# A change to a kernel

A Trainium2 kernel in Tile for eight cores. Each change is traced through the code before it is run; then its result is given, and at the end why.

## The reference

~~~python
import numpy as np
import jax
import jax.numpy as jnp
def _softmax(x, axis=-1):
    return jax.nn.softmax(x, axis=axis)
def _gelu(x):
    return jax.nn.gelu(x, approximate=True)
def _silu(x):
    return jax.nn.silu(x)
def _sigmoid(x):
    return jax.nn.sigmoid(x)
def _layernorm(x, axis=-1, eps=1e-05):
    m = jnp.mean(x, axis=axis, keepdims=True)
    v = jnp.var(x, axis=axis, keepdims=True)
    return (x - m) / jnp.sqrt(v + eps)
def _scatter_add(tgt, idx, src, axis=0):
    return tgt.at[idx].add(src)
def _segment_sum(src, seg, n):
    return jax.ops.segment_sum(src, seg, n)
kernel_name = 'mk_macaron_d1_jaxref_r8_4dd77e'
def setup_float32(seed: int=0):
    np.random.seed(seed)
    _w = jnp.asarray
    def _L0_attn_setup():
        import jax, jax.numpy as jnp
        import numpy as np
        from math import sqrt
        HEADS = 16
        MODEL_DIM = 128
        DIM_PER_HEAD = MODEL_DIM // HEADS
        MAX_REL_POS = 32
        ROPE_BASE = 10000.0
        NEG_INF = -1e+18
        def _rope_cos_sin(seq_len, dim):
            inv_freq = 1.0 / ROPE_BASE ** (jnp.arange(0, dim, 2, dtype=jnp.float32) / dim)
            t = jnp.arange(seq_len, dtype=jnp.float32)
            ang = jnp.outer(t, inv_freq)
            return (jnp.cos(ang), jnp.sin(ang))
        def _apply_rotary_interleave(x, cos, sin):
            B, H, L, D = x.shape
            x_ = x.reshape(B, H, L, D // 2, 2)
            xe, xo = (x_[..., 0], x_[..., 1])
            c = cos[None, None, :, :]
            s = sin[None, None, :, :]
            oe = xe * c - xo * s
            oo = xe * s + xo * c
            return jnp.stack([oe, oo], axis=-1).reshape(B, H, L, D)
        key = jax.random.key(0)
        ks = jax.random.split(key, 6)
        B, L = (2, 128)
        scale = 0.02
        x = jax.random.normal(ks[0], (B, L, MODEL_DIM), dtype=jnp.float32)
        w_q = jax.random.normal(ks[1], (MODEL_DIM, MODEL_DIM), dtype=jnp.float32) * scale
        w_k = jax.random.normal(ks[2], (MODEL_DIM, MODEL_DIM), dtype=jnp.float32) * scale
        w_v = jax.random.normal(ks[3], (MODEL_DIM, MODEL_DIM), dtype=jnp.float32) * scale
        w_o = jax.random.normal(ks[4], (MODEL_DIM, MODEL_DIM), dtype=jnp.float32) * scale
        rel_emb = jax.random.normal(ks[5], (2 * MAX_REL_POS + 1, DIM_PER_HEAD), dtype=jnp.float32) * scale
        return {'x': x, 'w_q': w_q, 'w_k': w_k, 'w_v': w_v, 'w_o': w_o, 'rel_emb': rel_emb}
    _L0_attn_in = _L0_attn_setup()
    def _L0_ffn_setup():
        import jax, jax.numpy as jnp
        import numpy as np
        NUM_EXPERTS = 8
        HIDDEN = 128
        FFN = 512
        BATCH = 2
        SEQ = 256
        key = jax.random.key(0)
        k_x, k_g, k_u, k_d = jax.random.split(key, 4)
        scale_in = 1.0 / np.sqrt(HIDDEN)
        scale_mid = 1.0 / np.sqrt(FFN)
        return {'hidden_states': jax.random.normal(k_x, (BATCH, SEQ, HIDDEN), dtype=jnp.float32), 'Wg': jax.random.normal(k_g, (NUM_EXPERTS, HIDDEN, FFN), dtype=jnp.float32) * scale_in, 'Wu': jax.random.normal(k_u, (NUM_EXPERTS, HIDDEN, FFN), dtype=jnp.float32) * scale_in, 'Wd': jax.random.normal(k_d, (NUM_EXPERTS, FFN, HIDDEN), dtype=jnp.float32) * scale_mid}
    _L0_ffn_in = _L0_ffn_setup()
    _d = {'L0_attn_x': _L0_attn_in['x'], 'L0_attn_w_q': _L0_attn_in['w_q'], 'L0_attn_w_k': _L0_attn_in['w_k'], 'L0_attn_w_v': _L0_attn_in['w_v'], 'L0_attn_w_o': _L0_attn_in['w_o'], 'L0_attn_rel_emb': _L0_attn_in['rel_emb'], 'L0_ffn_Wg': _L0_ffn_in['Wg'], 'L0_ffn_Wu': _L0_ffn_in['Wu'], 'L0_ffn_Wd': _L0_ffn_in['Wd']}
    _x0 = _d['L0_attn_x']
    _d['L0_attn_x'] = jax.random.normal(jax.random.fold_in(jax.random.key(0), 1), (8, 512, 128), dtype=_x0.dtype)
    del _x0
    return _d
def reference_float32(L0_attn_x, L0_attn_w_q, L0_attn_w_k, L0_attn_w_v, L0_attn_w_o, L0_attn_rel_emb, L0_ffn_Wg, L0_ffn_Wu, L0_ffn_Wd):
    def _L0_attn_ref(x, w_q, w_k, w_v, w_o, rel_emb):
        import jax, jax.numpy as jnp
        import numpy as np
        from math import sqrt
        HEADS = 16
        MODEL_DIM = 128
        DIM_PER_HEAD = MODEL_DIM // HEADS
        MAX_REL_POS = 32
        ROPE_BASE = 10000.0
        NEG_INF = -1e+18
        def _rope_cos_sin(seq_len, dim):
            inv_freq = 1.0 / ROPE_BASE ** (jnp.arange(0, dim, 2, dtype=jnp.float32) / dim)
            t = jnp.arange(seq_len, dtype=jnp.float32)
            ang = jnp.outer(t, inv_freq)
            return (jnp.cos(ang), jnp.sin(ang))
        def _apply_rotary_interleave(x, cos, sin):
            B, H, L, D = x.shape
            x_ = x.reshape(B, H, L, D // 2, 2)
            xe, xo = (x_[..., 0], x_[..., 1])
            c = cos[None, None, :, :]
            s = sin[None, None, :, :]
            oe = xe * c - xo * s
            oo = xe * s + xo * c
            return jnp.stack([oe, oo], axis=-1).reshape(B, H, L, D)
        B, L, _ = x.shape
        def shape(t):
            return t.reshape(B, L, HEADS, DIM_PER_HEAD).transpose(0, 2, 1, 3)
        q = shape(x @ w_q.T)
        k = shape(x @ w_k.T)
        v = shape(x @ w_v.T)
        cos, sin = _rope_cos_sin(L, DIM_PER_HEAD)
        q = _apply_rotary_interleave(q, cos, sin)
        k = _apply_rotary_interleave(k, cos, sin)
        q = q / sqrt(DIM_PER_HEAD)
        scores = jnp.einsum('bhqd,bhkd->bhqk', q, k)
        pos = jnp.arange(L)
        rel_idx = jnp.clip(pos[None, :] - pos[:, None], -MAX_REL_POS, MAX_REL_POS) + MAX_REL_POS
        rel = rel_emb[rel_idx]
        scores = scores + jnp.einsum('bhqd,qkd->bhqk', q, rel)
        causal = jnp.tril(jnp.ones((L, L), dtype=bool))
        scores = jnp.where(causal[None, None], scores, NEG_INF)
        attn = jax.nn.softmax(scores, axis=-1)
        ctx = jnp.einsum('bhqk,bhkd->bhqd', attn, v)
        ctx = ctx + jnp.einsum('bhqk,qkd->bhqd', attn, rel)
        out = ctx.transpose(0, 2, 1, 3).reshape(B, L, MODEL_DIM) @ w_o.T
        return out
    def _L0_ffn_ref(hidden_states, Wg, Wu, Wd):
        import jax, jax.numpy as jnp
        import numpy as np
        NUM_EXPERTS = 8
        HIDDEN = 128
        FFN = 512
        BATCH = 2
        SEQ = 256
        B, S, H = hidden_states.shape
        x = hidden_states.reshape(-1, H)
        def expert_step(acc, w):
            wg, wu, wd = w
            h = jax.nn.silu(x @ wg) * (x @ wu)
            return (acc + h @ wd, None)
        acc, _ = jax.lax.scan(expert_step, jnp.zeros_like(x), (Wg, Wu, Wd))
        return acc.reshape(B, S, H)
    x = L0_attn_x
    x = x + 0.5 * _L0_ffn_ref(_layernorm(x, axis=-1), L0_ffn_Wg, L0_ffn_Wu, L0_ffn_Wd)
    x = x + _L0_attn_ref(_layernorm(x, axis=-1), L0_attn_w_q, L0_attn_w_k, L0_attn_w_v, L0_attn_w_o, L0_attn_rel_emb)
    x = x + 0.5 * _L0_ffn_ref(_layernorm(x, axis=-1), L0_ffn_Wg, L0_ffn_Wu, L0_ffn_Wd)
    return x
_drawn_inputs = setup_float32
def setup_float32(seed=0):
    import zlib
    import numpy as np
    out = dict(_drawn_inputs(seed))
    spreads = {}
    factors = {'L0_attn_w_q': 8.0,
     'L0_attn_w_k': 8.0,
     'L0_attn_w_v': 8.0,
     'L0_attn_w_o': 8.0,
     'L0_attn_rel_emb': 8.0}
    for name, (base, spread) in spreads.items():
        noise = np.random.default_rng([zlib.crc32(name.encode()), seed]).standard_normal(out[name].shape)
        drawn = base * np.exp(spread * noise) if base else spread * noise
        out[name] = jnp.asarray(drawn.astype(out[name].dtype))
    for name, factor in factors.items():
        out[name] = (out[name] * factor).astype(out[name].dtype)
    return out
def setup_inputs():
    return {k: jnp.asarray(v).astype(jnp.bfloat16) for k, v in setup_float32(0).items()}
def reference(**inputs):
    out = reference_float32(**{k: v.astype(jnp.float32) for k, v in inputs.items()})
    return jax.tree.map(lambda v: v.astype(jnp.bfloat16), out)
~~~

## The kernel

This version passes the check below.

~~~python
import numpy as np
import ml_dtypes
import concourse.bass as bass
from concourse import mybir
ACT = mybir.ActivationFunctionType
ALU = mybir.AluOpType
BF = mybir.dt.bfloat16
F32 = mybir.dt.float32
I32 = mybir.dt.int32
L, C, H, D, E, F = 512, 128, 16, 8, 8, 512
NB = L // 128
HL = L // 2
def input_shard_spec():
    return {"L0_attn_x": (("core_a", "core_b", "hbm"), None, None)}
def _bf(a):
    return np.ascontiguousarray(a).astype(ml_dtypes.bfloat16)
def _consts():
    p = np.arange(128)
    d, j4, c4, h16 = p % 8, (p // 8) % 4, p // 32, p // 8
    inv = 1.0 / 10000.0 ** (np.arange(0, D, 2) / D)
    iv = inv[d // 2]
    angk = np.arange(L)[None, :] * iv[:, None]
    trigk = np.stack([np.cos(angk), np.sin(angk)], 1)
    qc = np.arange(128)
    pos = 16 * (qc // 4)[None, :] + 4 * c4[:, None] + (qc % 4)[None, :]
    angq = pos * iv[:, None]
    trigq = np.stack([np.cos(angq), np.sin(angq)], 1)
    trig = np.concatenate([trigq.reshape(128, 256), trigk.reshape(128, 1024)], 1)
    m4 = (j4[:, None] == np.arange(4)[None, :]) * 1.0
    sel = np.zeros((128, 4, 32))
    for c in range(4):
        for q in range(4):
            for dd in range(8):
                sel[32 * c + 8 * q + dd, c, dd] = 1.0
    bsel = np.zeros((128, 128))
    for i in range(4):
        bsel[32 * i + 8, 32 * i:32 * i + 32] = 1.0
    a1 = np.zeros((128, 64))
    for j in range(32):
        a1[32 - j, j] += 1.0
        a1[0, j] -= 1.0
        a1[j + 1, 32 + j] += 1.0
        a1[0, 32 + j] -= 1.0
    same_d = d[:, None] == d[None, :]
    repk = np.stack([same_d & (h16[:, None] == (4 * g + j4)[None, :]) for g in range(4)], 1) * 1.0
    repq = np.stack([same_d & (c4[:, None] == c4[None, :]) & (j4[:, None] == j) for j in range(4)], 1) * 1.0
    cb = np.concatenate([sel.reshape(128, 128), bsel, a1, repk.reshape(128, 512), repq.reshape(128, 512)], 1)
    return _bf(np.eye(128)), _bf(cb), m4.astype(np.float32), trig.astype(np.float32)
def kernel(tc, ins, outs):
    nc = tc.nc
    PE, DVE, SC, GP, SP = nc.tensor, nc.vector, nc.scalar, nc.gpsimd, nc.sync
    id_np, cb_np, cf_np, trig_np = _consts()
    id_d = nc.inline_tensor(id_np, name="cst_id")
    cb_d = nc.inline_tensor(cb_np, name="cst_bf")
    cf_d = nc.inline_tensor(cf_np, name="cst_f32")
    trig_d = nc.inline_tensor(trig_np, name="cst_trig")
    x_d = ins["L0_attn_x"]
    out_d = outs[0]
    WR = 272
    d_r = nc.dram_tensor("scr_r", [128 * WR], BF)
    d_t = nc.dram_tensor("scr_t", [128 * 1280], BF)
    d_j = nc.dram_tensor("scr_j", [256], BF)
    with tc.sbuf_pool(name="cst", bufs=1) as cst, tc.sbuf_pool(name="wrk", bufs=1) as wrk, tc.sbuf_pool(name="rot", bufs=3) as rot, tc.psum_pool(name="ps", bufs=1) as ps:
        x0 = cst.tile([128, NB, C], BF, name="x0")
        ident = cst.tile([128, 128], BF, name="ident")
        wg = cst.tile([128, E, F], BF, name="wg")
        wu = cst.tile([128, E, F], BF, name="wu")
        wd = cst.tile([128, E, 4, C], BF, name="wd")
        cb = cst.tile([128, cb_np.shape[1]], BF, name="cb")
        m4 = cst.tile([128, 4], F32, name="m4")
        trig = cst.tile([128, 1280], F32, name="trig")
        wqkvo = cst.tile([128, 4, C], BF, name="wqkvo")
        rel = cst.tile([33, D], BF, name="rel")
        rel0 = cst.tile([128, D], BF, name="rel0")
        zero = cst.tile([128, 1280], BF, name="zero")
        GP.memset(zero[:], 0.0)
        SP.dma_start(out=x0[:], in_=x_d[0].rearrange("(b p) c -> p b c", p=128))
        SC.dma_start(out=ident[:], in_=id_d[:, :])
        def ld(eng, t, nm, e0, e1):
            if nm == "Wd":
                eng.dma_start(out=t[:, e0:e1], in_=ins["L0_ffn_Wd"][e0:e1].rearrange("e (j p) c -> p e j c", p=128))
            else:
                eng.dma_start(out=t[:, e0:e1], in_=ins["L0_ffn_" + nm][e0:e1].rearrange("e p f -> p e f"))
        ld(SP, wg, "Wg", 0, 1)
        ld(SC, wu, "Wu", 0, 1)
        ld(SP, wd, "Wd", 0, 1)
        ld(SC, wu, "Wu", 1, 2)
        for e0, e1 in ((1, 2), (2, 4), (4, 6), (6, 8)):
            ld(SP, wg, "Wg", e0, e1)
            if e0 > 1:
                ld(SP, wu, "Wu", e0, e1)
            ld(SP, wd, "Wd", e0, e1)
            if e0 == 2:
                SP.dma_start(out=rel[:], in_=ins["L0_attn_rel_emb"][0:33, :])
                SP.dma_start(out=cb[:], in_=cb_d[:, :])
                for i, n in enumerate("qkvo"):
                    SP.dma_start(out=wqkvo[:, i, :], in_=ins[f"L0_attn_w_{n}"][:, :])
        SP.dma_start(out=m4[:], in_=cf_d[:, :])
        SP.dma_start(out=rel0[:], in_=ins["L0_attn_rel_emb"][0:1, :].to_broadcast([128, D]))
        SP.dma_start(out=trig[:], in_=trig_d[:, :])
        SP.dma_start(out=d_r[:].rearrange("(p f) -> p f", p=128), in_=zero[:, 0:WR])
        SP.dma_start(out=d_t[:].rearrange("(p f) -> p f", p=128), in_=zero[:])
        sel = cb[:, 0:128].rearrange("p (c r) -> p c r", c=4)
        bsel, a1 = cb[:, 128:256], cb[:, 256:320]
        repk = cb[:, 320:832].rearrange("p (g m) -> p g m", g=4)
        repq = cb[:, 832:1344].rearrange("p (g m) -> p g m", g=4)
        trigq = trig[:, 0:256].rearrange("p (t q) -> p t q", t=2)
        trigk = trig[:, 256:1280].rearrange("p (t l) -> p t l", t=2)
        wT = cst.tile([128, 5, C], BF, name="wT")
        wop = cst.tile([128, 4, C], BF, name="wop")
        rw = cst.tile([128, WR], BF, name="rw")
        tw = cst.tile([128, 1280], BF, name="tw")
        vs = cst.tile([128, NB, H, 32], BF, name="vs")
        warm = cst.tile([128, 8], F32, name="warm")
        GP.memset(warm[:], 0.0)
        mhalf = cst.tile([128, 2], F32, name='mhalf')
        GP.memset(mhalf[:], -0.5)
        SC.activation(warm[:], warm[:], ACT.Silu)
        def s_tile(nm):
            return ps.tile([128, 2, 512], F32, name=nm, tag="s", bufs=3)
        def y_tile(nm, shape=(128, 512), dt=F32):
            return ps.tile(list(shape), dt, name=nm, tag="y", bufs=2)
        def layernorm(xs, b0, nm, xT, tp):
            st = wrk.tile([128, 2, 6], F32, name=f"st{nm}")
            mv = wrk.tile([128, 2, 2], F32, name=f"mv{nm}")
            hv = wrk.tile([128, 2], F32, name=f"hv{nm}")
            tt = wrk.tile([128, 2], F32, name=f"nt{nm}")
            ri = wrk.tile([128, 2], I32, name=f"ri{nm}")
            rs = ri[:].bitcast(F32)
            xh = wrk.tile([128, 2, C], BF, name=f"xh{nm}")
            for b in range(2):
                DVE.bn_stats(out=st[:, b], in_=xs[:, b0 + b])
                DVE.bn_aggr(out=mv[:, b], in_=st[:, b])
            GP.tensor_scalar(hv[:], mv[:, :, 1], 1e-5, None, ALU.add)
            GP.tensor_tensor(rs, hv[:], mhalf[:], ALU.pow)
            for b in range(2):
                DVE.tensor_scalar(xh[:, b], xs[:, b0 + b], mv[:, b, 0:1], rs[:, b:b + 1], ALU.subtract, ALU.mult)
                PE.transpose(tp[:, b * 128:(b + 1) * 128], xh[:, b], ident[:])
            SC.copy(out=xT, in_=tp[:, 0:HL])
        def ffn_stream(xT, y, nm):
            pend = []
            started = [False, False]
            left = [E * 4 * 2] * 2
            def down():
                if not pend:
                    return
                h, e, js, hs = pend.pop()
                for jj, j in enumerate(js):
                    for hi, hf in enumerate(hs):
                        for b in range(2):
                            left[hf] -= 1
                            col = (jj * len(hs) + hi) * HL + b * 128
                            PE.matmul(y[hf][:, b * 128:(b + 1) * 128], lhsT=h[:, col:col + 128], rhs=wd[:, e, j], start=not started[hf], stop=left[hf] < 2, skip_group_check=True)
                            started[hf] = True
            def step(e, js, hs):
                p = s_tile("p" + nm)
                for w, t in ((wg, 0), (wu, 1)):
                    for jj, j in enumerate(js):
                        n = len(hs) * HL
                        PE.matmul(p[:, t, jj * n:(jj + 1) * n], lhsT=w[:, e, j * 128:(j + 1) * 128], rhs=xT[:, hs[0] * HL:hs[0] * HL + n], start=jj == 0, stop=True, skip_group_check=True)
                s = rot.tile([128, 512], BF, name="s" + nm, tag="fs")
                h = rot.tile([128, 512], BF, name="h" + nm, tag="fh")
                SC.activation(s[:], p[:, 0], ACT.Silu)
                DVE.tensor_tensor(h[:], p[:, 1], s[:], ALU.mult)
                down()
                pend.append((h, e, js, hs))
            return step, down
        def prep_weights():
            wps = ps.tile([128, 4, C], BF, name="wps", tag="s", bufs=3)
            for i in range(3):
                PE.transpose(wps[:, i], wqkvo[:, i], ident[:])
            DVE.tensor_scalar(wT[:, 0], wps[:, 0], float(D) ** -0.5, None, ALU.mult)
            DVE.tensor_copy(wT[:, 2], wps[:, 1])
            DVE.tensor_copy(wT[:, 4], wps[:, 2])
            yield
            for k in (0, 2):
                src = wT[:, k].rearrange("p (a t) -> p a t", t=2)
                dst = wT[:, k + 1].rearrange("p (a t) -> p a t", t=2)
                GP.tensor_scalar(dst[:, :, 0], src[:, :, 1], -1.0, None, ALU.mult)
                GP.tensor_copy(dst[:, :, 1], src[:, :, 0])
            wopad = wrk.tile([128, H, 32], BF, name="wopad")
            GP.memset(wopad[:], 0.0)
            GP.tensor_copy(wopad[:, :, 0:D], wqkvo[:, 3].rearrange("p (h d) -> p h d", h=H))
            GP.memset(vs[:], 0.0)
            GP.memset(vs[:, :, :, D:D + 1], 1.0)
            yield
            wps = ps.tile([128, 4, C], BF, name="wps2", tag="s", bufs=3)
            for g in range(4):
                PE.transpose(wps[:, g], wopad[:, 4 * g:4 * g + 4].rearrange("p a b -> p (a b)"), ident[:])
            SC.copy(out=wop[:], in_=wps[:])
            yield
            relrep = wrk.tile([33, 16, D], BF, name="relrep")
            GP.tensor_copy(relrep[:], rel[:].unsqueeze(1).to_broadcast([33, 16, D]))
            pr = s_tile("pr")
            PE.matmul(pr[:, 0, 0:32], lhsT=relrep[:].rearrange("p a b -> p (a b)"), rhs=a1[0:33, 32:64], start=True, stop=True)
            PE.matmul(pr[0:32, 1, 0:D], lhsT=a1[0:33, 0:32], rhs=rel[:], start=True, stop=True)
            xr = wrk.tile([128, 32], BF, name="xr")
            DVE.tensor_copy(xr[:], pr[:, 0, 0:32])
            xj = wrk.tile([32, D], BF, name="xj")
            DVE.tensor_copy(xj[:], pr[0:32, 1, 0:D])
            SP.dma_start(out=d_j[:].rearrange("(j d) -> j d", d=D), in_=xj[:])
            SP.dma_start(out=bass.AP(d_r, 113, [[8 * WR + 1, 16], [WR, 8], [1, 32]]), in_=xr[:])
            SP.dma_start(out=bass.AP(d_t, 0, [[1288, 128], [1, 256]]), in_=bass.AP(d_j, 0, [[0, 128], [1, 256]]))
            SP.dma_start(out=rw[:], in_=d_r[:].rearrange("(p f) -> p f", p=128))
            SP.dma_start(out=tw[:], in_=d_t[:].rearrange("(p f) -> p f", p=128))
            yield
        qbd = [cst.tile([128, 4, 4, 64], BF, name=f"qbd{i}") for i in range(2)]
        qb4 = [cst.tile([128, 4, 4, 64], BF, name=f"qb4{i}") for i in range(2)]
        ktr = cst.tile([128, 4, L], BF, name="ktr")
        x1 = cst.tile([128, NB, C], F32, name="x1")
        x2 = cst.tile([128, NB, C], F32, name="x2")
        xTa = [cst.tile([128, HL], BF, name=f"xTa{i}") for i in range(2)]
        xTc = cst.tile([128, L], BF, name="xTc")
        def prep_attn(hf):
            t0 = hf * HL
            tp = ps.tile([128, 512], BF, name="tpa", tag="s", bufs=3)
            layernorm(x1, 2 * hf, f"n{hf}", xTa[hf][:], tp)
            yield
            xT = xTa[hf]
            xc = xT[:].rearrange("p (n c q) -> p c n q", c=4, q=4)
            pq = s_tile("pq")
            for t in range(2):
                PE.matmul(pq[:, 1, t * HL:(t + 1) * HL], lhsT=wT[:, 2 + t], rhs=xT[:], start=t == 0, stop=True, skip_group_check=True)
            for t in range(2):
                for g in range(4):
                    for c in range(4):
                        PE.matmul(pq[32 * c:32 * c + 32, 0, (t * 4 + g) * 64:(t * 4 + g + 1) * 64], lhsT=wT[:, t, 32 * g:32 * g + 32], rhs=xc[:, c], start=t == 0 and g == 0, stop=True, skip_group_check=True)
            tk = rot.tile([128, 2, HL], F32, name="tk", tag="tk", bufs=2)
            DVE.tensor_tensor(tk[:], pq[:, 1].rearrange("p (t l) -> p t l", t=2), trigk[:, :, t0:t0 + HL], ALU.mult)
            kT = rot.tile([128, HL], BF, name="kT", tag="kT", bufs=2)
            DVE.tensor_tensor(kT[:], tk[:, 0], tk[:, 1], ALU.add)
            tq = rot.tile([128, 2, 4, 64], F32, name="tq", tag="tk", bufs=2)
            for t in range(2):
                DVE.tensor_tensor(tq[:, t], pq[:, 0, t * 256:(t + 1) * 256].rearrange("p (g q) -> p g q", g=4), trigq[:, t, hf * 64:hf * 64 + 64].unsqueeze(1).to_broadcast([128, 4, 64]), ALU.mult)
            qc = rot.tile([128, 4, 64], BF, name="qc", tag="qc", bufs=2)
            DVE.tensor_tensor(qc[:], tq[:, 0], tq[:, 1], ALU.add)
            yield
            for j in range(4):
                DVE.tensor_scalar(qbd[hf][:, j], qc[:], m4[:, j:j + 1], None, ALU.mult)
            pk = s_tile("pk")
            for g in range(4):
                PE.matmul(pk[:, g // 2, (g % 2) * HL:(g % 2 + 1) * HL], lhsT=repk[:, g], rhs=kT[:], start=g % 2 == 0, stop=True, skip_group_check=True)
            SC.copy(out=ktr[:, :, t0:t0 + HL], in_=pk[:].rearrange("p a (g l) -> p (a g) l", g=2))
            yield
            pb = s_tile("pb")
            for j in range(4):
                PE.matmul(pb[:, j // 2, (j % 2) * 256:(j % 2 + 1) * 256], lhsT=repq[:, j], rhs=qc[:].rearrange("p g q -> p (g q)"), start=j % 2 == 0, stop=True, skip_group_check=True)
            DVE.tensor_tensor(
                qb4[hf][:].rearrange("p j g (n q) -> p (j g n) q", q=4),
                pb[:].rearrange("p a (m q) -> p (a m) q", q=4),
                m4[:].unsqueeze(1).to_broadcast([128, 256, 4]),
                ALU.mult,
            )
            yield
            pv = s_tile("pv")
            for b in range(2):
                PE.matmul(pv[:, 0, b * 128:(b + 1) * 128], lhsT=xT[:, b * 128:(b + 1) * 128], rhs=wT[:, 4], start=b == 0, stop=True, skip_group_check=True)
            for b in range(2):
                DVE.tensor_tensor(vs[:, 2 * hf + b, :, 0:D], pv[:, 0, b * 128:(b + 1) * 128].rearrange("p (h d) -> p h d", d=D), rel0[:].unsqueeze(1).to_broadcast([128, H, D]), ALU.add)
            yield
        def scores(qb, kb):
            hf, w = qb // 2, (qb % 2) * 32
            pt = rot.tile([128, 4, H, 32], BF, name="pt", tag="pt", bufs=4)
            bs = range(8) if kb == qb else (range(2) if kb == qb - 1 else ())
            for pr in range(2):
                S = s_tile("S")
                Sv = S[:].rearrange("p c (g j q) -> p c g j q", g=4, j=4)
                for g in range(4):
                    for ci in range(2):
                        c = 2 * pr + ci
                        r = slice(32 * c, 32 * c + 32)
                        PE.matmul(Sv[:, ci, g], lhsT=ktr[r, g, kb * 128:kb * 128 + 128], rhs=qbd[hf][r, :, g, w:w + 32], start=g == 0, stop=g == 3 and not bs, skip_group_check=True)
                for b in bs:
                    c0 = (144 if kb == qb else 16) - 16 * b
                    for ci in range(2):
                        c = 2 * pr + ci
                        r = slice(32 * c, 32 * c + 32)
                        PE.matmul(Sv[:, ci, :, :, 4 * b:4 * b + 4], lhsT=rw[r, c0:c0 + 128], rhs=qb4[hf][r, :, :, w + 4 * b:w + 4 * b + 4].rearrange("p j g q -> p g j q"), start=False, stop=b == bs[-1], skip_group_check=True)
                ph = pt[:, 2 * pr:2 * pr + 2].rearrange("p c h q -> p c (h q)")
                SC.activation(ph, S[:], ACT.Exp)
                if kb == qb:
                    for ci in range(2):
                        c = 2 * pr + ci
                        GP.affine_select(pt[:, c].rearrange("p h (b q) -> p h b q", q=4), pt[:, c].rearrange("p h (b q) -> p h b q", q=4), [[0, 16], [16, 8], [1, 4]], ALU.is_ge, 0.0, base=4 * c, channel_multiplier=-1)
            return pt, bs
        class Query:
            def __init__(self, qb):
                self.qb = qb
                self.ctx = y_tile("ctx", (128, 4, 128))
                self.rb = y_tile("rb", (128, 8, H, 4))
                self.rstart = [True] * 4
            def accumulate(self, kb, pt, bs):
                qb, ctx, rb = self.qb, self.ctx, self.rb
                for g in range(4):
                    for i in range(4):
                        h = 4 * g + i
                        PE.matmul(ctx[32 * i:32 * i + 32, g].rearrange("p (b c q) -> p c b q", c=4, q=4), lhsT=vs[:, kb, h], rhs=pt[:, :, h].rearrange("p c (b q) -> p c b q", q=4), start=kb == 0 and g == 0, stop=False, skip_group_check=True)
                for m in range(len(bs) * 4):
                    b, c = m // 4, m % 4
                    t0 = (4 * m + (0 if kb == qb else 128)) * D
                    PE.matmul(rb[32 * c:32 * c + 32, b], lhsT=tw[:, t0:t0 + 32], rhs=pt[:, c, :, 4 * b:4 * b + 4], start=self.rstart[c], stop=kb == qb, skip_group_check=True)
                    self.rstart[c] = False
            def finish(self):
                qb, ctx, rb = self.qb, self.ctx, self.rb
                mm = rot.tile([128, 8, H, 4], BF, name="mm", tag="mm", bufs=2)
                DVE.tensor_tensor(mm[:].rearrange("p b h q -> p (b h) q"), rb[:].rearrange("p b h q -> p (b h) q"), m4[:].unsqueeze(1).to_broadcast([128, 128, 4]), ALU.mult)
                for c in range(4):
                    for i in range(4):
                        PE.matmul(
                            ctx[32 * i:32 * i + 32].rearrange("p g (b c q) -> p g b c q", c=4, q=4)[:, :, :, c, :],
                            lhsT=sel[:, c],
                            rhs=mm[:].rearrange("p b (g i) q -> p i g b q", i=4)[:, i],
                            start=False, stop=c == 3, skip_group_check=True,
                        )
                cs = rot.tile([128, 512], BF, name="cs", tag="cs", bufs=2)
                DVE.tensor_copy(cs[:], ctx[:].rearrange("p g q -> p (g q)"))
                la = s_tile("la")
                PE.matmul(la[:, 0], lhsT=bsel, rhs=cs[:], start=True, stop=True)
                rl = rot.tile([128, 512], F32, name="rl", tag="rl", bufs=2)
                DVE.reciprocal(rl[:], la[:, 0])
                cn = rot.tile([128, 4, 128], BF, name="cn", tag="cn", bufs=2)
                DVE.tensor_tensor(cn[:].rearrange("p g q -> p (g q)"), cs[:], rl[:], ALU.mult)
                for g in range(4):
                    PE.matmul(la[:, 1, 0:C], lhsT=cn[:, g], rhs=wop[:, g], start=g == 0, stop=g == 3)
                DVE.tensor_tensor(x2[:, qb], la[:, 1, 0:C], x1[:, qb], ALU.add)
        def run(gen, n=1):
            for _ in range(n):
                next(gen, None)
        with tc.manual_schedule(engines={mybir.EngineType.Activation}):
            xT1 = cst.tile([128, L], BF, name="xT1")
            for hf in range(2):
                tp = ps.tile([128, 512], BF, name="tp1", tag="s", bufs=3)
                layernorm(x0, 2 * hf, f"a{hf}", xT1[:, hf * HL:(hf + 1) * HL], tp)
            y = [y_tile(f"y1{hf}") for hf in range(2)]
            step, flush = ffn_stream(xT1, y, "a")
            pw = prep_weights()
            for e in range(4):
                for j in range(4):
                    step(e, [j], [0, 1])
                    if e >= 2:
                        run(pw)
            def evict(hf, dst, src):
                DVE.scalar_tensor_tensor(dst[:, 2 * hf:2 * hf + 2].rearrange("p b c -> p (b c)"), y[hf][:, 0:HL], 0.5, src[:, 2 * hf:2 * hf + 2].rearrange("p b c -> p (b c)"), ALU.mult, ALU.add)
            for e in range(4, 8):
                for j in range(0, 4, 2):
                    step(e, [j, j + 1], [0])
            pa = [prep_attn(0), prep_attn(1)]
            first = True
            for e in range(4, 8):
                for j in range(0, 4, 2):
                    step(e, [j, j + 1], [1])
                    if first:
                        evict(0, x1, x0)
                        first = False
                    else:
                        run(pa[0])
            flush()
            evict(1, x1, x0)
            run(pa[0], 9)
            units = [(qb, kb) for qb in range(NB) for kb in range(qb + 1)]
            pend, qs = None, {}
            def consume(p):
                (qb, kb), pt, bs = p
                if kb == 0:
                    qs[qb] = Query(qb)
                qs[qb].accumulate(kb, pt, bs)
                if kb == qb:
                    qs[qb].finish()
                    if qb == 1:
                        tp = ps.tile([128, 512], BF, name="tpc", tag="s", bufs=3)
                        layernorm(x2, 0, "c0", xTc[:, 0:HL], tp)
            for n, (qb, kb) in enumerate(units):
                r = scores(qb, kb)
                if pend:
                    consume(pend)
                pend = ((qb, kb),) + r
                if n < 3:
                    run(pa[1], 2)
            consume(pend)
            tp = ps.tile([128, 512], BF, name="tpc", tag="s", bufs=3)
            layernorm(x2, 2, "c1", xTc[:, HL:L], tp)
            yo = cst.tile([128, NB, C], BF, name="yo")
            y = [y_tile(f"y2{hf}") for hf in range(2)]
            step, flush = ffn_stream(xTc, y, "b")
            for hf in range(2):
                for e in range(8):
                    for j in range(0, 4, 2):
                        step(e, [j, j + 1], [hf])
                        if hf == 1 and e == 0 and j == 0:
                            evict(0, yo, x2)
            flush()
            evict(1, yo, x2)
        every = cst.tile([128, 8, NB * C], BF, name="every")
        with tc.collective(replica_groups=[list(range(8))], shared_outs=[every[:]], sems=1) as cc:
            (recv,) = cc.sems
            cc.remote_dma_broadcast_einops(every[:], yo[:].rearrange("p b c -> p (b c)"), remote_sem=recv, repeat="R p f -> S p R f")
            cc.wait_inc(recv, 16, acquire=[every[:]])
        for r in range(8):
            eng = nc.sync if r % 2 == 0 else nc.scalar
            eng.dma_start(out=out_d[r].rearrange("(b p) c -> p b c", p=128), in_=every[:, r].rearrange("p (b c) -> p b c", b=NB))
~~~

## The check

Each version is built for the chip and then run in the instruction-level simulator with its race detector on. The run must end, and the outputs must be finite and agree with the reference within bounds. A version can fail by a data race, a semaphore race, a deadlock, NaN or inf, wrong values, a read of memory that it has not written, or a refusal by the build. The simulator fills memory that was never written with NaN and refuses most reads of bytes that still belong to an earlier tile. Tile gives a tile its slot at its first write; tiles of one tag take their slots in the order in which the code first writes them, while other ready work may be reordered; a deadlock over slots is found when the kernel is built.

## Change 1, to the kernel above

~~~diff
--- before.py
+++ after.py
@@ -32,9 +32,13 @@
         for q in range(4):
             for dd in range(8):
                 sel[32 * c + 8 * q + dd, c, dd] = 1.0
-    bsel = np.zeros((128, 128))
+    p36 = np.zeros((128, 128))
     for i in range(4):
-        bsel[32 * i + 8, 32 * i:32 * i + 32] = 1.0
+        for dd in range(8):
+            p36[32 * i + dd, 8 * i + dd] = 1.0
+        p36[32 * i + 8, 32 + i] = 1.0
+    k, cc, bb, q4 = np.ogrid[0:128, 0:4, 0:8, 0:4]
+    caus = (16 * bb + 4 * cc + q4 >= k) * 1.0
     a1 = np.zeros((128, 64))
     for j in range(32):
         a1[32 - j, j] += 1.0
@@ -44,7 +48,7 @@
     same_d = d[:, None] == d[None, :]
     repk = np.stack([same_d & (h16[:, None] == (4 * g + j4)[None, :]) for g in range(4)], 1) * 1.0
     repq = np.stack([same_d & (c4[:, None] == c4[None, :]) & (j4[:, None] == j) for j in range(4)], 1) * 1.0
-    cb = np.concatenate([sel.reshape(128, 128), bsel, a1, repk.reshape(128, 512), repq.reshape(128, 512)], 1)
+    cb = np.concatenate([sel.reshape(128, 128), p36, a1, repk.reshape(128, 512), repq.reshape(128, 512), caus.reshape(128, 128)], 1)
     return _bf(np.eye(128)), _bf(cb), m4.astype(np.float32), trig.astype(np.float32)
 def kernel(tc, ins, outs):
     nc = tc.nc
@@ -73,8 +77,13 @@
         rel = cst.tile([33, D], BF, name="rel")
         rel0 = cst.tile([128, D], BF, name="rel0")
         zero = cst.tile([128, 1280], BF, name="zero")
-        GP.memset(zero[:], 0.0)
-        SP.dma_start(out=x0[:], in_=x_d[0].rearrange("(b p) c -> p b c", p=128))
+        mhalf = cst.tile([128, 2], F32, name="mhalf")
+        junk = cst.tile([128, 2], F32, name="junk")
+        GP.memset(mhalf[:], -0.5)
+        GP.memset(junk[:], 1.0)
+        GP.tensor_tensor(junk[:, 0:1], junk[:, 0:1], mhalf[:, 0:1], ALU.pow)
+        for hf in range(2):
+            SP.dma_start(out=x0[:, 2 * hf:2 * hf + 2], in_=x_d[0, hf * HL:(hf + 1) * HL].rearrange("(b p) c -> p b c", p=128))
         SC.dma_start(out=ident[:], in_=id_d[:, :])
         def ld(eng, t, nm, e0, e1):
             if nm == "Wd":
@@ -98,44 +107,40 @@
         SP.dma_start(out=m4[:], in_=cf_d[:, :])
         SP.dma_start(out=rel0[:], in_=ins["L0_attn_rel_emb"][0:1, :].to_broadcast([128, D]))
         SP.dma_start(out=trig[:], in_=trig_d[:, :])
-        SP.dma_start(out=d_r[:].rearrange("(p f) -> p f", p=128), in_=zero[:, 0:WR])
-        SP.dma_start(out=d_t[:].rearrange("(p f) -> p f", p=128), in_=zero[:])
         sel = cb[:, 0:128].rearrange("p (c r) -> p c r", c=4)
-        bsel, a1 = cb[:, 128:256], cb[:, 256:320]
+        p36, a1 = cb[:, 128:164], cb[:, 256:320]
         repk = cb[:, 320:832].rearrange("p (g m) -> p g m", g=4)
         repq = cb[:, 832:1344].rearrange("p (g m) -> p g m", g=4)
+        caus = cb[:, 1344:1472].rearrange("p (c q) -> p c q", c=4)
         trigq = trig[:, 0:256].rearrange("p (t q) -> p t q", t=2)
         trigk = trig[:, 256:1280].rearrange("p (t l) -> p t l", t=2)
-        wT = cst.tile([128, 5, C], BF, name="wT")
-        wop = cst.tile([128, 4, C], BF, name="wop")
+        wT = cst.tile([128, 6, C], BF, name="wT")
         rw = cst.tile([128, WR], BF, name="rw")
         tw = cst.tile([128, 1280], BF, name="tw")
         vs = cst.tile([128, NB, H, 32], BF, name="vs")
         warm = cst.tile([128, 8], F32, name="warm")
-        GP.memset(warm[:], 0.0)
-        mhalf = cst.tile([128, 2], F32, name='mhalf')
-        GP.memset(mhalf[:], -0.5)
+        DVE.memset(warm[:], 0.0)
         SC.activation(warm[:], warm[:], ACT.Silu)
         def s_tile(nm):
             return ps.tile([128, 2, 512], F32, name=nm, tag="s", bufs=3)
-        def y_tile(nm, shape=(128, 512), dt=F32):
-            return ps.tile(list(shape), dt, name=nm, tag="y", bufs=2)
-        def layernorm(xs, b0, nm, xT, tp):
+        def y_tile(nm, tag, shape=(128, 512)):
+            return ps.tile(list(shape), F32, name=nm, tag=tag, bufs=1)
+        def layernorm(xs, b0, nm, xT, tp, defer=False):
             st = wrk.tile([128, 2, 6], F32, name=f"st{nm}")
             mv = wrk.tile([128, 2, 2], F32, name=f"mv{nm}")
             hv = wrk.tile([128, 2], F32, name=f"hv{nm}")
-            tt = wrk.tile([128, 2], F32, name=f"nt{nm}")
-            ri = wrk.tile([128, 2], I32, name=f"ri{nm}")
-            rs = ri[:].bitcast(F32)
+            rs = wrk.tile([128, 2], F32, name=f"rs{nm}")
             xh = wrk.tile([128, 2, C], BF, name=f"xh{nm}")
             for b in range(2):
                 DVE.bn_stats(out=st[:, b], in_=xs[:, b0 + b])
                 DVE.bn_aggr(out=mv[:, b], in_=st[:, b])
-            GP.tensor_scalar(hv[:], mv[:, :, 1], 1e-5, None, ALU.add)
-            GP.tensor_tensor(rs, hv[:], mhalf[:], ALU.pow)
+            DVE.tensor_scalar(hv[:], mv[:, :, 1], 1e-5, None, ALU.add)
+            GP.tensor_tensor(rs[:], hv[:], mhalf[:], ALU.pow)
             for b in range(2):
                 DVE.tensor_scalar(xh[:, b], xs[:, b0 + b], mv[:, b, 0:1], rs[:, b:b + 1], ALU.subtract, ALU.mult)
                 PE.transpose(tp[:, b * 128:(b + 1) * 128], xh[:, b], ident[:])
+            if defer:
+                return lambda: SC.copy(out=xT, in_=tp[:, 0:HL])
             SC.copy(out=xT, in_=tp[:, 0:HL])
         def ffn_stream(xT, y, nm):
             pend = []
@@ -167,27 +172,22 @@
             return step, down
         def prep_weights():
             wps = ps.tile([128, 4, C], BF, name="wps", tag="s", bufs=3)
-            for i in range(3):
+            for i in range(4):
                 PE.transpose(wps[:, i], wqkvo[:, i], ident[:])
             DVE.tensor_scalar(wT[:, 0], wps[:, 0], float(D) ** -0.5, None, ALU.mult)
             DVE.tensor_copy(wT[:, 2], wps[:, 1])
-            DVE.tensor_copy(wT[:, 4], wps[:, 2])
+            DVE.tensor_copy(wT[:, 4:6], wps[:, 2:4])
             yield
             for k in (0, 2):
                 src = wT[:, k].rearrange("p (a t) -> p a t", t=2)
                 dst = wT[:, k + 1].rearrange("p (a t) -> p a t", t=2)
                 GP.tensor_scalar(dst[:, :, 0], src[:, :, 1], -1.0, None, ALU.mult)
                 GP.tensor_copy(dst[:, :, 1], src[:, :, 0])
-            wopad = wrk.tile([128, H, 32], BF, name="wopad")
-            GP.memset(wopad[:], 0.0)
-            GP.tensor_copy(wopad[:, :, 0:D], wqkvo[:, 3].rearrange("p (h d) -> p h d", h=H))
+            GP.memset(zero[:], 0.0)
+            SP.dma_start(out=d_r[:].rearrange("(p f) -> p f", p=128), in_=zero[:, 0:WR])
+            SP.dma_start(out=d_t[:].rearrange("(p f) -> p f", p=128), in_=zero[:])
             GP.memset(vs[:], 0.0)
             GP.memset(vs[:, :, :, D:D + 1], 1.0)
-            yield
-            wps = ps.tile([128, 4, C], BF, name="wps2", tag="s", bufs=3)
-            for g in range(4):
-                PE.transpose(wps[:, g], wopad[:, 4 * g:4 * g + 4].rearrange("p a b -> p (a b)"), ident[:])
-            SC.copy(out=wop[:], in_=wps[:])
             yield
             relrep = wrk.tile([33, 16, D], BF, name="relrep")
             GP.tensor_copy(relrep[:], rel[:].unsqueeze(1).to_broadcast([33, 16, D]))
@@ -214,8 +214,11 @@
         def prep_attn(hf):
             t0 = hf * HL
             tp = ps.tile([128, 512], BF, name="tpa", tag="s", bufs=3)
-            layernorm(x1, 2 * hf, f"n{hf}", xTa[hf][:], tp)
-            yield
+            fin = layernorm(x1, 2 * hf, f"n{hf}", xTa[hf][:], tp, True)
+            yield
+            yield
+            yield
+            fin()
             xT = xTa[hf]
             xc = xT[:].rearrange("p (n c q) -> p c n q", c=4, q=4)
             pq = s_tile("pq")
@@ -279,15 +282,14 @@
                 ph = pt[:, 2 * pr:2 * pr + 2].rearrange("p c h q -> p c (h q)")
                 SC.activation(ph, S[:], ACT.Exp)
                 if kb == qb:
-                    for ci in range(2):
-                        c = 2 * pr + ci
-                        GP.affine_select(pt[:, c].rearrange("p h (b q) -> p h b q", q=4), pt[:, c].rearrange("p h (b q) -> p h b q", q=4), [[0, 16], [16, 8], [1, 4]], ALU.is_ge, 0.0, base=4 * c, channel_multiplier=-1)
+                    pc = pt[:, 2 * pr:2 * pr + 2]
+                    DVE.tensor_tensor(pc, pc, caus[:, 2 * pr:2 * pr + 2].unsqueeze(2).to_broadcast([128, 2, H, 32]), ALU.mult)
             return pt, bs
         class Query:
             def __init__(self, qb):
                 self.qb = qb
-                self.ctx = y_tile("ctx", (128, 4, 128))
-                self.rb = y_tile("rb", (128, 8, H, 4))
+                self.ctx = y_tile("ctx", "c", (128, 4, 128))
+                self.rb = y_tile("rb", "r", (128, 8, H, 4))
                 self.rstart = [True] * 4
             def accumulate(self, kb, pt, bs):
                 qb, ctx, rb = self.qb, self.ctx, self.rb
@@ -314,15 +316,20 @@
                         )
                 cs = rot.tile([128, 512], BF, name="cs", tag="cs", bufs=2)
                 DVE.tensor_copy(cs[:], ctx[:].rearrange("p g q -> p (g q)"))
-                la = s_tile("la")
-                PE.matmul(la[:, 0], lhsT=bsel, rhs=cs[:], start=True, stop=True)
-                rl = rot.tile([128, 512], F32, name="rl", tag="rl", bufs=2)
-                DVE.reciprocal(rl[:], la[:, 0])
-                cn = rot.tile([128, 4, 128], BF, name="cn", tag="cn", bufs=2)
-                DVE.tensor_tensor(cn[:].rearrange("p g q -> p (g q)"), cs[:], rl[:], ALU.mult)
+                la = ps.tile([128, 512], F32, name="la", tag="r", bufs=1)
+                lv = la[:, 0:144].rearrange("p (g m) -> p g m", g=4)
                 for g in range(4):
-                    PE.matmul(la[:, 1, 0:C], lhsT=cn[:, g], rhs=wop[:, g], start=g == 0, stop=g == 3)
-                DVE.tensor_tensor(x2[:, qb], la[:, 1, 0:C], x1[:, qb], ALU.add)
+                    PE.matmul(lv[:, g], lhsT=cs[:, 128 * g:128 * g + 128], rhs=p36, start=g == 0, stop=True, skip_group_check=True)
+                rl = rot.tile([128, 4, 4], F32, name="rl", tag="rl", bufs=2)
+                DVE.reciprocal(rl[:], lv[:, :, 32:36])
+                cn = rot.tile([128, H, D], BF, name="cn", tag="cn", bufs=2)
+                DVE.tensor_tensor(cn[:].rearrange("p (g i) d -> p g i d", g=4), lv[:, :, 0:32].rearrange("p g (i d) -> p g i d", i=4), rl[:].unsqueeze(3).to_broadcast([128, 4, 4, D]), ALU.mult)
+                lt = la[:, 256:320].bitcast(BF)
+                PE.transpose(lt, cn[:].rearrange("p h d -> p (h d)"), ident[:])
+                ct = rot.tile([128, 128], BF, name="ct", tag="ct", bufs=2)
+                DVE.tensor_copy(ct[:], lt)
+                PE.matmul(la[:, 384:512], lhsT=ct[:], rhs=wT[:, 5], start=True, stop=True, skip_group_check=True)
+                DVE.tensor_tensor(x2[:, qb], la[:, 384:512], x1[:, qb], ALU.add)
         def run(gen, n=1):
             for _ in range(n):
                 next(gen, None)
@@ -331,7 +338,7 @@
             for hf in range(2):
                 tp = ps.tile([128, 512], BF, name="tp1", tag="s", bufs=3)
                 layernorm(x0, 2 * hf, f"a{hf}", xT1[:, hf * HL:(hf + 1) * HL], tp)
-            y = [y_tile(f"y1{hf}") for hf in range(2)]
+            y = [y_tile(f"y1{hf}", "cr"[hf]) for hf in range(2)]
             step, flush = ffn_stream(xT1, y, "a")
             pw = prep_weights()
             for e in range(4):
@@ -375,12 +382,12 @@
                     consume(pend)
                 pend = ((qb, kb),) + r
                 if n < 3:
-                    run(pa[1], 2)
+                    run(pa[1], 3)
             consume(pend)
             tp = ps.tile([128, 512], BF, name="tpc", tag="s", bufs=3)
             layernorm(x2, 2, "c1", xTc[:, HL:L], tp)
             yo = cst.tile([128, NB, C], BF, name="yo")
-            y = [y_tile(f"y2{hf}") for hf in range(2)]
+            y = [y_tile(f"y2{hf}", "cr"[hf]) for hf in range(2)]
             step, flush = ffn_stream(xTc, y, "b")
             for hf in range(2):
                 for e in range(8):
~~~

### Trace

1. Hunks in order.
- Constants: `bsel` becomes `p36`; `caus` is appended to `cb`.
- Head: `mhalf` moves up, `junk` is new, the `x0` load is split in two, and the `zero` memset and its two DMAs move into `prep_weights`.
- Views: `p36`, `caus`; `wT` has 6 slots; `wop` goes; `warm` is set by DVE.
- `y_tile` takes a tag "c" or "r", each `bufs=1`.
- `layernorm`: `hv` on DVE, `rs` a plain F32 tile, optional `defer`.
- `prep_weights`: four transposes, one stage fewer.
- `prep_attn`: the copy is delayed over three yields.
- `scores`: `affine_select` becomes a multiply by `caus`.
- `finish`: `la` moves from tag "s" to tag "r" and the normalisation is rebuilt.
- `run(pa[1], 3)` replaces 2.

2. Constant offsets. The widths are 128+128+64+512+512+128 = 1472. `a1` stays at 256:320, `repk` at 320:832, `repq` at 832:1344, `caus` at 1344:1472. The `cb` tile takes its width from `cb_np.shape[1]`. `p36` uses columns 0..35 and is read as 128:164. All agree.

3. Head. `GP.memset(mhalf[:], -0.5)` and `GP.memset(junk[:], 1.0)` precede the pow, which reads column 0 of both and gives 1. The split load reads 256 rows per half, `(b p)` with b=2, into `x0[:, 0:2]` and `x0[:, 2:4]`: the same placement as one load. `warm` is written by DVE before `SC.activation` reads it, and Tile sets that wait.

4. Moved zeroing. Can the scatter into `d_r` now overtake the zero fill? Stage 2 issues memset, then both zero DMAs. Stage 3 issues the write at offset 113 of `d_r`, the write to `d_t`, then the reads into `rw` and `tw`. The Trainium skill, on DMA, warns that sharing a queue does not order a DMA behind an earlier one's writes, so a completion wait is needed here. Tile tracks RAW, WAR and WAW on these tensors and writes the waits. The nearby chain `d_j` write then `d_j` read needs that same tracking. Every generator stage runs: `run(pw)` is called 8 times at e=2,3, and three yields remain. `rw` and `tw` are written before `scores`.

5. Layernorm. `hv` is read by GP and `rs` is written by `GP.tensor_tensor(rs[:], hv[:], mhalf[:], ALU.pow)`; all sit in SBUF. The wrk names carry the suffix a0, a1, n0, n1, c0 or c1, so none repeats.

6. Deferred copy and tag "s", three slots. In the hf=1 loop, step 0 evicts and step 1 is followed by the first `next`, which writes `tpa`. Then come step 2 and next 2, step 3 and next 3, step 4 and next 4, where `fin()` runs. So three p tiles are written while `tpa` is held. Does the third of them need `tpa`'s slot? The ACT order is fixed: silu of step 2, 3, 4, then the copy. A strict rotation would give step 4 the slot of `tpa`, and the silu would wait for a copy behind it. Tile, however, takes slots from a free pool: step 2's slot is free after its Silu and its DVE multiply, and neither depends on `tpa`. With two slots circulating, steps 2, 3 and 4 all proceed. The transposes into `tpa` need `x1` half 0, hence `evict(0)`, hence the last hf=0 `down()`, which step 0 of the hf=1 loop issued. No cycle follows.

7. `pa[1]`. After n=0: nexts 1 to 3, with `tpa` held. n=1: S, S use the other two slots and are freed by Exp; consume(0,0) needs no "s" slot now, as `la` left; then `fin()` with pq, then pk, then pb. n=2: scores(1,1), consume(1,0), then pv and the end of the generator. Eight calls finish it and nine are made. n=3 is scores(2,0), the first reader of `qbd[1]`, all written; `vs` blocks 2 and 3 are written too. `pa[0]` gets 7 + 9 calls, enough.

8. Tags "c" and "r". Banks: 3×2 + 1 + 1 = 8. First writes in "r": y1[1], rb0, la0, rb1, la1, rb2, la2, rb3, la3, y2[1]. Could a later `rb` be written before `la` in code? `Query(1)` is built in consume (1,0), after finish of qb 0. For qb=3, kb=0 has empty `bs`, so rb3 starts at kb=2, still after la2. `la` waits for the `mm` read of `rb`, and `la` is first written by matmuls of `cs`, which follow the `sel` matmuls that read `mm`. "c" runs y1[0], ctx0..ctx3, y2[0]; `cs` frees `ctx`. No holder waits for its successor.

9. Numbers in `finish`. `cs` is [32i+row, 128g+query]. `PE.matmul(lv[:, g], lhsT=cs[...], rhs=p36)` gives [query, 36]: column 8i+dd is the numerator, 32+i is row 8, the sum column set by `vs[:, :, :, D:D + 1]`. Rows 9..31 are zero from the memset and `sel`, so no NaN enters. Query order is (b c q), 16b+4c+q, natural. `cn` head 4g+i lies at (4g+i)·8+d, the model order. `wT[:, 5]` is the transpose of w_o, [in, out], so the last matmul is ctx @ w_o.T.

10. PSUM bits in `la`. g=0 with start clears the bank's bits and writes 0:36; g=1,2,3 find clear bits at 36.., 72.., 108..143 and overwrite, as the Trainium skill's PSUM page states for a matmul without `first_mm`. The transpose writes 128 bf16 into 1024..1279 bytes, unit step and even, so whole words. It clears bits but no data, and `lv` was already read to make `cn`. The last matmul clears bits after `ct` copied `lt`. The same-bank DVE reads and PE writes form one dependency chain: lv, rl, cn, lt, ct, 384:512, x2. No collision can occur.

11. Operands. `DVE.reciprocal` and the `cn` multiply have one PSUM input each; `rl` broadcasts over D to [128,4,4,8], matching `lv`'s view. `lt` is bf16 like `cn`. A bitcast of a 64-column F32 slice to bf16 gives 128 columns, if the builder scales the last dimension; that line is not printed.

12. Causal multiply. `caus` at (k, c, 4b+q) is 16b+4c+q >= k, the select's condition with base 4c and multiplier -1. The broadcast is [128,2,16,32], equal to `pc`. In place with identical addresses. Could a masked exp be inf, so that inf·0 gives NaN? Projection std is about √128·0.16 = 1.8, score std near 3.3 after the 8^-0.5 scale; overflow needs about 88. Masked scores are finite and far below that, and S is fully written by the four g matmuls.

13. Weighing. No fault followed from the code. The riskiest new access is `tpa` held across three p tiles, closed by slot release from a free pool after `DVE.tensor_tensor(h[:], p[:, 1], s[:], ALU.mult)`. Next is the shared bank of `la`, closed by the data chain. The forecast is a pass, with a residual chance of a slot deadlock.

Verdict before the run: it passes the check (chance of passing: 84 in 100).

### Result

The version passed the check.

## Why change 1 passed

A near version gave wrong values:

~~~text
AssertionError: relative error 2.952809e-01 > 2e-2
assert 0.2952808700614086 < 0.02
~~~

From that version to this one:

~~~diff
--- before.py
+++ after.py
@@ -383,5 +383,5 @@
                 pend = ((qb, kb),) + r
                 if n < 3:
-                    run(pa[1], 2)
+                    run(pa[1], 3)
             consume(pend)
             tp = ps.tile([128, 512], BF, name="tpc", tag="s", bufs=3)
~~~

A place that breaks easily is the stage count of `prep_attn(1)`. The change puts two extra bare `yield`s before `fin()`, so the generator has seven yields where the earlier kernel had five. Its calls come only from `run(pa[1], …)` under `if n < 3:`; no later call drains it, unlike `pa[0]`, which gets `run(pa[0], 9)`.

With 2 per unit there are six calls: layernorm, nothing, nothing, `fin()` through `qc`, `qbd` with `ktr`, then `qb4`. The seventh stage, the only one that puts values into `vs[:, 2 * hf + b, :, 0:D]` for blocks 2 and 3, is never traced. Those bytes are not unwritten: `GP.memset(vs[:], 0.0)` zeroed them, and column `D` holds 1.0. So keys 256 to 511 count in the softmax sum while adding no value and no `rel0`. This is finite and wrong, which fits the 2.95e-01 against 2e-2 with no NaN or read refusal; the message names no tile, but the near version differs only in that line.

With 3 there are nine calls. The seventh comes at n=2, in code before `accumulate(2, …)` of query block 2 reads `vs`, so Tile orders it first. The earlier kernel's six calls covered its five stages. The rule is Python generator counting, from the code.

The trace in hindsight. The forecast was right. Step 7 decided it: "Eight calls finish it and nine are made". Recounted, seven calls do all the work and an eighth only exhausts the generator, so six fall one stage short. Step 13 ranked the `tpa` slot and the `la` bank above this count, though the near run shows the count had a margin that 2 would have lost. The pass settles, for the build and simulator, the slot doubt of step 6 (which leaned on free-pool allocation), the moved zero fill of step 4, and the unprinted `bitcast` scaling of step 11. It settles none of them for the chip: not run.

To carry over. When a change adds `yield`s to a generator advanced by a fixed number of calls, recount stages against calls, and see whether a skipped last stage would leave zeroed bytes that give finite, wrong values.
